# A change to a kernel

A Trainium2 kernel in raw Bass. Each change is traced through the code before it is run; then its result is given, and at the end why.

## The inputs

From the reference program:

~~~python
kernel_name = 'mk_decoder_postln_d2_seqx_r8_0d206c'
~~~

The reference program's inputs, by name, type and shape:

~~~text
x: float32 [2, 512, 128]
ctx_768: float32 [2, 32, 96]
mask_BxS2_bk0: bool [2, 32]
mask_BxS_bf1: bool [2, 512]
mask_BxS2_bf1: bool [2, 32]
L0_attn_W_in: float32 [512, 128]
L0_attn_conv_w: float32 [256, 1, 4]
L0_attn_conv_b: float32 [256]
L0_attn_W_gates: float32 [512, 256]
L0_attn_b_gates: float32 [512]
L0_attn_forget_base: float32 [256]
L0_attn_W_out: float32 [128, 256]
L0_attn_gamma1: float32 [128]
L0_attn_gamma2: float32 [128]
L0_attn_W_grow: float32 [512, 128]
L0_attn_W_shrink: float32 [128, 256]
L0_xattn_W_q: float32 [128, 512]
L0_xattn_W_k: float32 [96, 512]
L0_xattn_W_v: float32 [96, 512]
L0_xattn_W_o: float32 [512, 128]
L0_xattn_b_o: float32 [128]
L0_ffn_w_ln1: float32 [128]
L0_ffn_w_ln2: float32 [128]
L0_ffn_W_kvd: float32 [128, 32]
L0_ffn_W_qd: float32 [128, 32]
L0_ffn_W_ku: float32 [32, 64]
L0_ffn_W_qu: float32 [32, 64]
L0_ffn_W_vu: float32 [32, 128]
L0_ffn_W_ropeq: float32 [32, 64]
L0_ffn_W_ropek: float32 [128, 64]
L0_ffn_W_o: float32 [128, 128]
L0_ffn_Wg_s: float32 [128, 128]
L0_ffn_Wu_s: float32 [128, 128]
L0_ffn_Wd_s: float32 [128, 128]
L0_ffn_Wg_r: float32 [7, 128, 128]
L0_ffn_Wu_r: float32 [7, 128, 128]
L0_ffn_Wd_r: float32 [7, 128, 128]
L0_ffn_W_router: float32 [128, 7]
L0_ffn_routing_bias: float32 [7]
L1_attn_A: float32 [128, 16]
L1_attn_Wd: float32 [128, 128]
L1_attn_bd: float32 [128]
L1_attn_Wb: float32 [16, 128]
L1_attn_bb: float32 [16]
L1_attn_Wc: float32 [16, 128]
L1_attn_bc: float32 [16]
L1_xattn_Wq: float32 [128, 128]
L1_xattn_Wk: float32 [96, 128]
L1_xattn_Wv: float32 [96, 128]
L1_xattn_W_film_in: float32 [128, 256]
L1_xattn_b_film_in: float32 [256]
L1_xattn_W_film_out: float32 [128, 256]
L1_xattn_b_film_out: float32 [256]
L1_xattn_g_norm_in: float32 [128]
L1_xattn_b_norm_in: float32 [128]
L1_xattn_g_norm_out: float32 [128]
L1_xattn_b_norm_out: float32 [128]
L1_xattn_g_ffn: float32 [128]
L1_xattn_b_ffn: float32 [128]
L1_xattn_W1: float32 [128, 512]
L1_xattn_b1: float32 [512]
L1_xattn_W2: float32 [512, 128]
L1_xattn_b2: float32 [128]
L1_xattn_log_dt: float32 [128]
L1_xattn_A_re: float32 [128, 64]
L1_xattn_A_im: float32 [128, 64]
L1_xattn_C_re: float32 [128, 64]
L1_xattn_C_im: float32 [128, 64]
L1_xattn_D_skip: float32 [128]
L1_xattn_mod_gate: float32 []
L1_ffn_gate_w: float32 [8, 128]
L1_ffn_wg: float32 [8, 128, 176]
L1_ffn_wu: float32 [8, 128, 176]
L1_ffn_wd: float32 [8, 176, 128]
L1_ffn_swg: float32 [128, 352]
L1_ffn_swu: float32 [128, 352]
L1_ffn_swd: float32 [352, 128]
~~~

## The kernel

This version passes the check below. Parts that the changes do not touch are left out, as marked.

~~~python
import math
from contextlib import ExitStack
import concourse.bass as bass
import numpy as np
from concourse import mybir
F32 = mybir.dt.float32
BF16 = mybir.dt.bfloat16
U8 = mybir.dt.uint8
U32 = mybir.dt.uint32
ALU = mybir.AluOpType
ACT = mybir.ActivationFunctionType
X = mybir.AxisListType.X
B, T, D = 2, 512, 128
NT = T // 128
J = 32
CD = 96
H0, H1 = 8, 4
NH, HD = 16, 8
GH = 8
E0, E1 = 7, 8
U0 = E0 + 1
I1 = 176
R1 = E1 * I1
N1 = R1 + 2 * I1
UB1 = -(-N1 // 128)
RB1 = R1 // 128
NS = 16
PA, PB_ = 16, 32
NF = 512
NFB = NF // 128
BIG = 2.0 ** 100
TWO_PI = 6.2831845
ROUND = 1.5 * 2.0 ** 23
C6 = 6
KROWS = C6 * HD + 3
def _ln(t):
    return [f"{t}.sq", f"{t}.l", f"{t}.r"]
_U = list(range(U0))
_N = list(range(NS))
_K = list(range(UB1))
_HP = list(range(NH // 2))
_ATT_PE = [x for h in range(NH // 2) for x in
           [f"st{h}.X", f"st{h}.Y", f"st{h}.Z"] + ([f"vp{h - 1}"] if h else [])] + [f"vp{NH // 2 - 1}"]
STEPS = {
    "pe": [
# ... lines 46 to 50 left out
        "f1.ss", "rt", "wt", *[f"{n}{u}" for u in range(U0 + 1) for n in ("fg", "fu", "fw", "fd")
                               if not (u == 0 and n == "fd") and not (u == U0 and n != "fd")
                               and not (u == U0 - 1 and n == "fw")],
        "ln3.c", "ln3.v", "bc", "de", *[f"{n}{i}" for i in range(NS + 1) for n in ("bn", "cn", "yn")
                                        if not (i == 0 and n == "yn") and not (i == NS and n != "yn")],
        "ln4.c", "ln4.v", "xb.s", "xb.t", "fl0", "fl1", "fl2", "fl3", "lni.c", "lni.v", "xit",
        "inv", "lnf.c", "lnf.v", "w10", "w11", "w12", "w13", "w2", "lno.c", "lno.v", "ln5.c", "ln5.v",
        "rt1", "wt1", *[f"{n}{k}" for k in range(UB1 + 1) for n in ("eg", "eu", "ew", "ed")
                        if not (k == 0 and n == "ed") and not (k == UB1 and n != "ed")
                        and not (k >= RB1 and n == "ew")],
        "ln6.c", "ln6.v"],
    "act": [
# ... lines 63 to 66 left out
        "f1.sq", "f1.l", "f1.n", "f1.m", "f1.r", "rt", "wt", *[f"sl{u}" for u in _U], *_ln("ln3"),
        "bc", "ab", "ex", "sp", *[f"{n}{i}" for i in _N for n in ("aa", "bb")], *_ln("ln4"),
        "xb.e", "xb.a", "s0", "s1", "s2", "s3", *_ln("lni"), "lni.g", "xit", *_ln("lnf"), "lnf.g",
        "u0", "u1", "u2", "u3", *_ln("lno"), "lno.g", *_ln("ln5"), "rt1", "wt1", *[f"el{k}" for k in _K],
        *_ln("ln6")],
    "dve": [
# ... lines 73 to 78 left out
        "xf", "lg", "pd", "pr", "gt", "ge", "gx", "gm", "rk", "we", "ws", "wi", "wn", "wh", "wr", "wm", "wl",
        *[f"{n}{u}" for u in _U for n in ("hu", "hw") if not (u == U0 - 1 and n == "hw")], "s3", "X3",
        "bh", "br", "bm", "bs", "bl", "rl", *[f"{n}{i}" for i in _N for n in ("sc", "hc")], "s4", "X4",
        "xb.m", "xb.d", "xb.u", "xb.i", "xb.k", "xb.p", "lni.x", "sk", "fo", "fp", "xt",
        "lnf.x", "xt2", "lno.x", "s5", "X5",
        "mx", "ms", "su", "iv", "pr1", "gt1", "ge1", "gx1", "gm1", "rk1", "we1", "ws1", "wa1", "wi1", "wn1",
        "wh1", "wr1", "wm1", "wl1",
        *[f"{n}{k}" for k in _K for n in ("eu", "ew") if not (k >= RB1 and n == "ew")], "s6", "X6"],
    "pool": ["dl", "dx", *[f"by{i}" for i in _N], "lni.z", "xin"],
}
_HALF = (0, 1)
STEPS_W = {
    "pe": ["kv", "m0", "v0", "k1", "m1", "f0", "f1", *[f"kp{c}" for c in range(8)], "kt", "kf0", "kf1",
           *[f"xf{c}{i}" for c in _HALF for i in _HALF]],
    "act": ["fb.a", "fb.e", "fb.l", "kv0", "kv", "v0", "k1", "vr", "dt", "th", "sh", "sy",
            *[f"{n}{c}" for c in _HALF for n in ("eQ", "eP", "sQ", "s1", "s2")], *[f"kp{c}" for c in range(8)],
            "kl", "kf0", "kf1"],
    "dve": ["km", "kb0", "kb1", "tm", "m0a", "m0b", "m1", "VF0", "VF1", *[f"dc{i}" for i in range(1, 27)],
            *[f"{n}{c}" for c in _HALF for n in ("rr", "ii", "ri", "ir", "yr", "yi")]],
    "pool": ["va0", "va1", "fb.r", "fb.s", "fb.c", "bh", "bf", "bf1", "zr", "zi", "u",
             "u2", "ka", "kb", "kc", "kd", "ke", "kf",
             *[f"{n}{c}" for c in _HALF for n in ("tQ", "aQ", "tP", "aP", "kQ", "mQ", "gQ", "k1", "n1", "g1",
                                                   "k2", "n2", "g2", "Q", "T1", "T2", "U1", "U2", "P")]],
}
def layouts():
    groups = {
        "vec": [("g1", 1), ("g2", 1), ("cw", 8), ("cb", 2), ("bg", 4), ("fb", 2), ("bo", 1), ("wl1", 1), ("wl2", 1),
                ("A", NS), ("bd", 1), ("bBC", 1), ("gni", 1), ("bni", 1), ("gff", 1), ("bff", 1), ("gno", 1),
                ("bno", 1), ("b1", 4), ("b2", 1), ("bfi", 4), ("Ds", 1), ("mg", 1), ("eps", 1), ("q25", 1),
                ("one", 1), ("phq", 1), ("ph1", 1), ("ph2", 1), ("rb", NT * E0), ("tri0", E0 * E0),
                ("tri1", E1 * E1)],
        "hawk": [("Win", 512), ("Wga", 1024), ("Wou", 256), ("Wgr", 512), ("Wsh", 256)],
        "xa0": [("Wk", 512), ("Wv", 512), ("WqT", 512), ("Wo", 512), ("ctx", B * J)],
        "sq": [("Cm", 128), ("ones", 128), ("id", 128)],
        "mla": [("lat", 64), ("kx", 128), ("kr", 128), ("ks", 128), ("q", 128), ("qs", 128), ("v", 128), ("o", 128),
                ("COSk", T), ("SINk", T), ("COSq", T), ("SINq", T)],
        "moe0": [("g", 128 * U0), ("u", 128 * U0), ("d", 128 * U0), ("r", E0)],
        "late": [("Wd", 128), ("WBC", 96), ("WqT", 128), ("Wk", 128), ("Wv", 128), ("film", 512), ("W1", 512),
                 ("W2", 512), ("gate", E1)],
        "s4d": [("Are", 128), ("Aim", 128), ("Cre", 128), ("Cim", 128), ("ldt", 128), ("lb", PB_), ("la", PA)],
        "dft": [("F", NT * 2 * NF), ("G", 2 * NF // 128 * T)],
        "ffn1": [("g", 128 * UB1), ("u", 128 * UB1), ("d", 128 * UB1)],
        "bf": [("id", 128), ("mS", 128), ("mT", 128), ("one", 128)],
        "sel0": [("s", 128 * E0)],
        "selA": [("s", 128 * 2 * NS)],
        "sel1": [("s", 128 * RB1)],
    }
    out = {}
    for g, items in groups.items():
        at, d = 0, {}
        for name, n in items:
            d[name] = (at, n)
            at += n
        out[g] = (d, at)
    return out
BF_GROUPS = ("bf", "sel0", "selA", "sel1")
def build(nc, dram, out):
    lay = layouts()
    with ExitStack() as ctx:
        def sb(name, shape, dt=F32):
            return ctx.enter_context(nc.sbuf_tensor(name, shape, dt))
        lanes = (0, 1, "w")
        sems = {(e, l): ctx.enter_context(nc.semaphore(f"{e}_steps_{l}")) for e in STEPS for l in lanes}
        order = {(e, l): (STEPS_W if l == "w" else STEPS)[e] for e in STEPS for l in lanes}
        place = {k: {n: i + 1 for i, n in enumerate(v)} for k, v in order.items()}
        for k, v in order.items():
            assert len(place[k]) == len(v), k
        said = {k: 0 for k in order}
        def done(engine, lane, name):
            k = (engine, lane)
            assert place[k][name] == said[k] + 1, (k, name, "expected", order[k][said[k]])
            said[k] += 1
            return sems[k], 1
        def after(engine, lane, name):
            return sems[engine, lane], place[engine, lane][name]
        loads = {n: ctx.enter_context(nc.semaphore(f"load_{n}")) for n in
                 ["x0", "x1", "vec", "hawk", "xa0", "sq", "mla", "moe0", "late", "s4d", "dft", "ffn1", "bf", "sel0",
                  "selA", "sel1", "km", "kr", "tm"]}
        stack = {(w, b): ctx.enter_context(nc.semaphore(f"stack_{w}{b}")) for w in "kqm" for b in range(B)}
        kshuf = ctx.enter_context(nc.semaphore("kernel_rows_moved"))
        stored = ctx.enter_context(nc.semaphore("stored"))
        PS = ctx.enter_context(nc.psum_tensor("PS", [128, 8, T], F32))
        RA = sb("RA", [128, lay["hawk"][1] + lay["xa0"][1]])
        RR = sb("RR", [128, 16384])
        SL = 16
        AR = [sb(f"AR{b}", [128, SL, T]) for b in range(B)]
        def flat(b, i, j):
            return AR[b][:, i:j, :].rearrange("p a t -> p (a t)")
        tiles = {}
        for g, (d, n) in lay.items():
            if g == "hawk":
                tiles[g] = RA[:, 0:n]
            elif g == "xa0":
                tiles[g] = RA[:, lay["hawk"][1]:lay["hawk"][1] + n]
            elif g == "moe0":
                tiles[g] = RA[:, 0:n]
            elif g == "sel0":
                at = lay["moe0"][1] + 1
                tiles[g] = RA[:, at:at + n // 2].bitcast(BF16)
            elif g == "dft":
                tiles[g] = RR[:, 0:n]
            elif g == "ffn1":
                tiles[g] = RR[:, 8192:8192 + n]
            elif g == "selA":
                tiles[g] = RR[:, 13600:13600 + n // 2].bitcast(BF16)
            elif g == "sel1":
                tiles[g] = RR[:, 15648:15648 + n // 2].bitcast(BF16)
            elif g == "s4d":
                tiles[g] = flat(1, 14, 16)[:, 0:n]
            else:
                tiles[g] = sb(f"W_{g}", [128, n], BF16 if g in BF_GROUPS else F32)[:, :]
        def w(group, name, a=0, n=None):
            c, full = lay[group][0][name]
            return tiles[group][:, c + a:c + a + (full if n is None else n)]
        def vec(name, i=0):
            return w("vec", name, i, 1)
        Xin = [sb(f"x_in{b}", [128, T]) for b in range(B)]
        kmask_w, krow_w, tmask_w = (sb("kmask", [128, B * H0 * J // 4], U32), sb("krow", [1, B * (H0 + H1) * J // 4], U32),
                                    sb("tmask", [128, B * NT // 4], U32))
        kmask, krow, tmask = (m[:, :].bitcast(U8) for m in (kmask_w, krow_w, tmask_w))
        tmaskf = sb("tmaskf", [128, B * NT])
        krowb = sb("krowb", [1, B * (H0 + H1) * J], BF16)
        pre = flat(0, 11, 14)
        kmaskf, KTs, VTs, K1s, Vrep = (pre[:, 0:512], pre[:, 512:768], pre[:, 768:1024], pre[:, 1024:1088],
                                       pre[:, 1088:1344])
        M0 = sb("M0", [128, B, H0 * J])
        V0 = sb("V0", [128, B, 2, 128])
        M1 = sb("M1", [128, B, H1 * J])
        VF = sb("VF", [128, B, 512])
        small = sb("small", [128, 64])
        fcoef, bhalf, bfilm = small[:, 0:2], small[:, 2:6], small[:, 6:10]
        fb_r, fb_a, fb_e, fb_l = small[:, 10:12], small[:, 12:14], small[:, 14:16], small[:, 16:18]
        st = [sb(f"stats{b}", [128, 1024]) for b in range(B)]
        spb = [sb(f"parts{b}", [128, NT, 48], BF16) for b in range(B)]
        wT = [sb(f"wT{b}", [48, T], BF16) for b in range(B)]
        Vaug = [sb(f"Vaug{b}", [128, NT, NH, HD + 1]) for b in range(B)]
        KL = sb("KL", [128, NT, 128])
        Kf = sb("Kf", [128, 2, NFB, 128])
        QT = RR[:, 0:4096].rearrange("p (d l) -> p d l", l=PB_)
        PT = RR[:, 4096:6144].rearrange("p (d l) -> p d l", l=PA)
        Ksb = RR[0:PA, 6144:10240]
        Kdl = RR[:, 10240:10752]
        KV = [[RR[:, (2 * b + i) * 4096:(2 * b + i + 1) * 4096].bitcast(BF16).rearrange("p (h t) -> p h t", h=NH)
               for b in range(B)] for i in range(2)]
        Kst, Qst = KV
        P = [flat(s_, 11, 16) for s_ in range(2)]
        XT = flat(0, 11, 13).rearrange("p (j b d) -> p j b d", j=NT, b=B)
        Yf = flat(1, 11, 15).rearrange("p (c f n) -> p c f n", c=2, f=NFB)
        Zt = flat(0, 13, 15).rearrange("p (c n) -> p c n", c=2)
        def A(b, i):
            return AR[b][:, i, :]
        def S(b, c, n):
            return st[b][:, c:c + n]
        def dct(i):
            return flat(1, 11, 14)[:, 128 * i:128 * i + 128]
        def tb(name):
            at, l = {"tQ": (6144, PB_), "gQ": (8192, PB_), "eQ": (10240, PB_),
                     "tP": (12288, PA), "g1": (13312, PA), "g2": (14336, PA), "eP": (15360, PA)}[name]
            return RR[:, at:at + 64 * l].rearrange("p (d l) -> p d l", l=l)
        def bank(i):
            return PS[:, i, :]
        def own(b, i):
            return PS[:, 4 * b + i, :]
        def grid(ap, k):
            return ap.rearrange("p (a k) -> p a k", k=k)
        def over(ap, shape, at):
            return ap.unsqueeze(at).to_broadcast(shape)
        half = [[flat(b, 8, 11)[:, 256 * i:256 * i + 256].bitcast(BF16) for i in range(6)] for b in range(B)]
        KP = [half[b][0:3] for b in range(B)]
        QP = [half[b][3:6] for b in range(B)]
        block = ctx.enter_context(nc.Block())
        @block.sync
        def _(sp):
            def load(name, dst, src=None):
                sp.dma_start(dst, dram[name] if src is None else src).then_inc(loads[name], 16)
            load("x0", Xin[0][:, :], dram["x"][:, 0:T])
            load("vec", tiles["vec"])
            load("sq", tiles["sq"])
            load("hawk", tiles["hawk"])
            load("x1", Xin[1][:, :], dram["x"][:, T:2 * T])
            load("s4d", tiles["s4d"])
            load("km", kmask_w[:, :])
            load("kr", krow_w[:, :])
            load("tm", tmask_w[:, :])
            load("xa0", tiles["xa0"])
            load("late", tiles["late"])
            load("bf", tiles["bf"])
            load("mla", tiles["mla"])
            def parts(which, b):
                dst, hi, mid, lo, rows = {
                    "k": (Kst[b], KP[b][0], KP[b][1], KP[b][2], "hmhlhm"),
                    "q": (Qst[b], QP[b][0], QP[b][1], QP[b][2], "hhmhlm")}[which]
                for c, part in enumerate(rows):
                    src = {"h": hi, "m": mid, "l": lo}[part]
                    sp.dma_start(dst[c * HD:(c + 1) * HD, :, :], src).then_inc(stack[which, b], 16)
            sp.wait_ge(*after("act", "w", "kp7"))
            for a in range(PA):
                sp.dma_start(Kdl[:, PB_ * a:PB_ * a + PB_], Ksb[a:a + 1, :].rearrange("p (d l) -> p d l", l=PB_))\
                    .then_inc(kshuf, 16)
            for b in range(B):
                sp.wait_ge(*after("pe", "w", "kt"))
                if b == 0:
                    for q in range(B):
                        sp.dma_start(Kst[q][C6 * HD:KROWS, :, :], dram["ones"].rearrange("p (h t) -> p h t", h=NH))\
                            .then_inc(stack["k", q], 16)
                sp.wait_ge(*after("dve", b, "kl"))
                parts("k", b)
                sp.wait_ge(*after("dve", b, "ql"))
                parts("q", b)
            for b in range(B):
                sp.wait_ge(*after("pe", b, "xa.o"))
            load("moe0", tiles["moe0"])
            load("sel0", tiles["sel0"])
            for b in range(B):
                sp.wait_ge(*after("act", b, "nmt"))
                sp.dma_start(Qst[b][C6 * HD:KROWS, :, :], wT[b][:, :]).then_inc(stack["m", b], 16)
            for b in range(B):
                sp.wait_ge(*after("pe", b, f"st{NH // 2 - 1}.Z"))
            load("selA", tiles["selA"])
            load("dft", tiles["dft"])
            load("ffn1", tiles["ffn1"])
            load("sel1", tiles["sel1"])
            for b in range(B):
                sp.wait_ge(*after("dve", b, "X6"))
                sp.dma_start(out[:, b * T:(b + 1) * T], Xin[b][:, :]).then_inc(stored, 16)
            sp.wait_ge(stored, 16 * B)
        @block.tensor
        def _(pe):
            mm, tr = nc.tensor.matmul, nc.tensor.transpose
            def layernorm(b, t, ready, i=0):
                pe.wait_ge(*ready)
                mm(own(b, i), w("sq", "Cm"), A(b, 0), start=True, stop=True).then_inc(*done("pe", b, f"{t}.c"))
                pe.wait_ge(*after("act", b, f"{t}.sq"))
                mm(own(b, i + 1), w("sq", "ones"), A(b, 1), start=True, stop=True).then_inc(*done("pe", b, f"{t}.v"))
            def squares(b, t, i):
                pe.wait_ge(*after("act", b, f"{t}.sq"))
                mm(own(b, i), w("sq", "ones"), A(b, 1), start=True, stop=True).then_inc(*done("pe", b, f"{t}.ss"))
            pe.wait_ge(loads["xa0"], 16)
            ctxT = w("xa0", "ctx")
            for i, name in enumerate(("Wk", "Wv")):
# ... lines 319 to 349 left out
            for h in range(H1):
                p0 = 32 * h
                last = mm(bank(1 + h)[:, 0:64] if h < 3 else bank(7)[:, 0:64],
                          w("late", "WqT")[p0:p0 + 32, :], K1s[p0:p0 + 32, :], start=True, stop=True)
            last.then_inc(*done("pe", "w", "m1"))
# ... lines 355 to 396 left out
            for b in range(B):
                layernorm(b, "ln1", after("dve", b, "s1"), 1)
            pe.wait_ge(loads["bf"], 16)
            pe.wait_ge(*after("dve", "w", "kb1"))
            for b in range(B):
                pe.wait_ge(*after("dve", b, "X1"))
                for p in range(2):
                    for i in range(2):
                        c = own(b, p)[:, 256 * i:256 * i + 256]
                        mm(c, Xin[b][:, 128 * (2 * p + i):128 * (2 * p + i) + 128], M0[:, b, :], start=True, stop=False)
                        last = mm(c, w("bf", "one")[0:1, :], krowb[:, 256 * b:256 * b + 256], start=False, stop=True)
                    last.then_inc(*done("pe", b, f"xa.s{p}"))
            for b in range(B):
                for p in range(2):
                    pe.wait_ge(*after("dve", b, f"xa.p{p}"))
                    for g in range(2):
                        for i in range(2):
                            tt = 128 * (2 * p + i)
                            last = tr(own(b, 2 + g)[:, tt:tt + 128],
                                      A(b, 2 + p)[:, 256 * i + 128 * g:256 * i + 128 * g + 128], w("sq", "id"))
                    last.then_inc(*done("pe", b, f"xa.t{p}"))
            for b in range(B):
# ... lines 419 to 434 left out
            for j in range(NT):
                last = tr(bank(0)[:, 128 * j:128 * j + 128], Kdl[:, 128 * j:128 * j + 128], w("sq", "id"))
            last.then_inc(*done("pe", "w", "kt"))
            pe.wait_ge(loads["mla"], 16)
# ... lines 439 to 459 left out
            def max_unit(b, pair, u):
# ... lines 461 to 465 left out
                segs = {"A": [(hs[0], 3, 0)], "B": [(hs[0], 2, 0), (hs[0], 0, 384)],
                        "C": [(hs[1], 3, 0)], "D": [(hs[1], 2, 0), (hs[1], 0, 384)],
                        "E": [(hs[0], 1, 0), (hs[1], 1, 256)]}[u]
                rows = C6 * HD
                for h, qt, c in segs:
                    n_ = 128 * (qt + 1)
                    mm(ring[:, c:c + n_], Qst[b][0:rows, h, 128 * qt:128 * qt + 128], Kst[b][0:rows, h, 0:n_],
                       start=True, stop=False)
                    last = mm(ring[:, c + n_ - 128:c + n_], w("bf", "id"), w("bf", "mS"), start=False, stop=True)
                last.then_inc(*done("pe", b, f"mx{pair}.{u}"))
            def score_unit(b, pair, u):
# ... lines 477 to 483 left out
                for h, kb, c in segs:
                    n_ = T - 128 * kb
                    o = bank(first + c // T)[:, c % T:c % T + n_]
                    mm(o, Kst[b][0:KROWS, h, 128 * kb:128 * kb + 128], Qst[b][0:KROWS, h, 128 * kb:T],
                       start=True, stop=False)
                    last = mm(o[:, 0:128], w("bf", "id"), w("bf", "mT"), start=False, stop=True)
                last.then_inc(*done("pe", b, f"st{pair}.{u}"))
            def values(b, pair):
# ... lines 492 to 499 left out
                for i in range(2):
                    h = 2 * pair + i
                    for qt in range(NT):
                        for kb in range(qt + 1):
                            col = (2048 + 256 * i if kb == 2 else 1024 * i + base[kb][0]) + 128 * (qt - kb)
                            c = (qt * GH + h % GH) * (HD + 1)
                            last = mm(bank(7)[:, c:c + HD + 1], P[pair % 2][:, col:col + 128], Vaug[b][:, kb, h, :],
                                      start=(kb == 0), stop=(kb == qt))
                last.then_inc(*done("pe", b, f"vp{pair}"))
            def minus_max(b):
                pe.wait_ge(*after("dve", b, "nl"))
                for i in range(NT):
                    last = tr(bank(0).bitcast(BF16)[0:48, 128 * i:128 * i + 128], spb[b][:, i, :], w("bf", "id"))
                last.then_inc(*done("pe", b, "nmt"))
            def attention_out(b):
                for g in range(NH // GH):
                    pe.wait_ge(*after("dve", b, f"y{g}"))
                for i in range(NT):
                    last = tr(bank(0)[:, 128 * i:128 * i + 128], A(b, 4)[:, 128 * i:128 * i + 128], w("sq", "id"))
                last.then_inc(*done("pe", b, "yt"))
                pe.wait_ge(*after("act", b, "yt"))
                mm(bank(1), w("mla", "o"), A(b, 5), start=True, stop=True).then_inc(*done("pe", b, "mo"))
# ... lines 522 to 560 left out
            attention_out(1)
            def route(b, r, group, name, n, i):
                for t in range(NT):
                    last = mm(own(b, i)[:, n * t:n * t + n], A(b, 2)[:, 128 * t:128 * t + 128], w(group, name),
                              start=True, stop=True)
                last.then_inc(*done("pe", b, r))
            def turn_weights(b, name, ready, n, i):
                pe.wait_ge(*ready)
                for t in range(NT):
                    last = tr(own(b, i).bitcast(BF16)[0:n, 128 * t:128 * t + 128], spb[b][:, t, 0:n], w("bf", "id"))
                last.then_inc(*done("pe", b, name))
            pe.wait_ge(loads["moe0"], 16)
            pe.wait_ge(loads["sel0"], 16)
            pe.wait_ge(*after("dve", 1, "x2a"))
            for b in range(B):
# ... lines 576 to 579 left out
            for b in range(B):
                turn_weights(b, "wt", after("dve", b, "wl"), 3 * E0, 2)
            def unit(b, k, last_k, routed, group, sel, rows, x, n):
                g, u, ww, d = n
                if k <= last_k:
# ... lines 585 to 608 left out
            for b in range(B):
                layernorm(b, "ln3", after("dve", b, "s3"), 0)
            pe.wait_ge(loads["selA"], 16)
            for b in range(B):
                pe.wait_ge(*after("dve", b, "X3"))
# ... lines 614 to 640 left out
            def forward(o, c, f, rhs):
                for j in range(NT):
                    last = mm(o, w("dft", "F", 1024 * j + 512 * c + 128 * f, 128), rhs(j), start=(j == 0),
                              stop=(j == NT - 1))
                return last
# ... lines 646 to 666 left out
            for b in range(B):
                pe.wait_ge(*after("act", b, "s1"))
                mm(own(b, 0), w("sq", "Cm"), Xin[b][:, :], start=True, stop=True).then_inc(*done("pe", b, "lni.c"))
                pe.wait_ge(*after("act", b, "lni.sq"))
                mm(own(b, 1), w("sq", "ones"), A(b, 1), start=True, stop=True).then_inc(*done("pe", b, "lni.v"))
            for b in range(B):
                pe.wait_ge(*after("pool", b, "xin"))
# ... lines 674 to 719 left out
            pe.wait_ge(loads["ffn1"], 16)
            pe.wait_ge(loads["sel1"], 16)
            for b in range(B):
                pe.wait_ge(*after("act", b, "wt1"))
# ... lines 724 to 729 left out
        def _(act):
            def f(out_, in_, func, step, bias=0.0, scale=1.0):
                nc.scalar.activation(out_, in_, func, bias=bias, scale=scale).then_inc(*done("act", *step))
            def inverse_deviation(b, t, src, stat):
                act.wait_ge(*after("pe", b, f"{t}.c"))
                f(A(b, 1), src, ACT.Square, (b, f"{t}.sq"))
                act.wait_ge(*after("pe", b, f"{t}.v"))
                f(A(b, 7), stat, ACT.Ln, (b, f"{t}.l"), scale=1.0 / D, bias=vec("eps"))
                act.wait_ge(*after("act", b, f"{t}.l"))
                f(A(b, 7), A(b, 7), ACT.Exp, (b, f"{t}.r"), scale=-0.5)
            def layernorm(t, i=0):
                for b in range(B):
                    inverse_deviation(b, t, own(b, i), own(b, i + 1))
            def root_mean_square(t, i, bias=None):
                for b in range(B):
                    act.wait_ge(*after("pe", b, f"{t}.ss"))
# ... lines 746 to 862 left out
            def parts_of_max(b):
                act.wait_ge(*after("pe", b, "nmt"))
                f(wT[b][0:48, :], bank(0).bitcast(BF16)[0:48, 0:T], ACT.Copy, (b, "nmt"))
            def probabilities(b, pair):
                s_ = pair % 2
                for u, (b0, n, c) in {"X": (2, 2, 0), "Y": (4, 2, 1024), "Z": (6, 1, 2048)}.items():
                    act.wait_ge(*after("pe", b, f"st{pair}.{u}"))
                    if u == "X":
                        if pair >= 2:
                            act.wait_ge(*after("pe", b, f"vp{pair - 2}"))
                        elif b:
                            act.wait_ge(*after("pe", 0, f"vp{NH // 2 - 2 + pair}"))
                    f(P[s_][:, c:c + n * T], PS[:, b0:b0 + n, :].rearrange("p a t -> p (a t)"), ACT.Exp,
                      (b, f"st{pair}.{u}"))
# ... lines 877 to 881 left out
            def attention_out(b):
                act.wait_ge(*after("pe", b, "yt"))
                f(A(b, 5), bank(0), ACT.Copy, (b, "yt"))
# ... lines 885 to 938 left out
            def affine(b, t, src, dst, g, off):
                act.wait_ge(*after("dve", b, f"{t}.x"))
                f(A(b, dst), A(b, src), ACT.Identity, (b, f"{t}.g"), scale=vec(g), bias=vec(off))
# ... lines 942 to 973 left out
        def _(dve):
            def tt(out_, a, b_, op, step):
                nc.vector.tensor_tensor(out_, a, b_, op).then_inc(*done("dve", *step))
            def ts(out_, a, s1, s2, op0, op1, step):
                nc.vector.tensor_scalar(out_, a, s1, s2, op0, op1).then_inc(*done("dve", *step))
            def stt(out_, a, s1, b_, op0, op1, step):
                nc.vector.scalar_tensor_tensor(out_, a, s1, b_, op0, op1).then_inc(*done("dve", *step))
            def red(out_, a, op, step):
                nc.vector.tensor_reduce(out_, a, X, op).then_inc(*done("dve", *step))
            def inv(out_, a, step):
                nc.vector.reciprocal(out_, a).then_inc(*done("dve", *step))
            def mine(lane, name):
                dve.wait_ge(*after("dve", lane, name))
            def normed(b, t, name, i, x=None):
                dve.wait_ge(*after("act", b, f"{t}.r"))
                tt(Xin[b][:, :], own(b, i), A(b, 7), ALU.mult, (b, name))
# ... lines 990 to 1080 left out
            def coef(op, *a):
                n[0] += 1
                op(*a, ("w", f"dc{n[0]}"))
                mine("w", f"dc{n[0]}")
# ... lines 1085 to 1149 left out
            def split_max(b):
                mine(b, f"mx{NH // 2 - 1}.E")
                m = S(b, 64, NT * NH).rearrange("p (t h) -> p t h", h=NH)
                res = S(b, 128, NT * NH).rearrange("p (t h) -> p t h", h=NH)
                hi, mid, lo = (spb[b][:, :, NH * c:NH * c + NH] for c in range(3))
                ts(hi, m, -1.0, None, ALU.mult, ALU.bypass, (b, "nh"))
                mine(b, "nh")
                stt(res, m, -1.0, hi, ALU.mult, ALU.subtract, (b, "nr"))
                mine(b, "nr")
                nc.vector.tensor_copy(mid, res).then_inc(*done("dve", b, "nm"))
                mine(b, "nm")
                tt(lo, res, mid, ALU.subtract, (b, "nl"))
            def attended(b, g):
                dve.wait_ge(*after("pe", b, f"vp{(g + 1) * GH // 2 - 1}"))
                o = bank(7)[:, 0:NT * GH * (HD + 1)].rearrange("p (k e) -> p k e", e=HD + 1)
                r_ = S(b, 192 + 32 * g, 32)
                inv(r_.unsqueeze(2), o[:, :, HD:HD + 1], (b, f"ri{g}"))
                mine(b, f"ri{g}")
                y = A(b, 4).rearrange("p (t g h d) -> p g t h d", t=NT, g=NH // GH, d=HD)[:, g]
                tt(y, o[:, :, 0:HD].rearrange("p (t h) d -> p t h d", t=NT),
                   r_.rearrange("p (t h) -> p t h", t=NT).unsqueeze(3).to_broadcast([128, NT, GH, HD]),
                   ALU.mult, (b, f"y{g}"))
            def attention_out(b):
                dve.wait_ge(*after("pe", b, "mo"))
                tt(A(b, 3), bank(1), Xin[b][:, :], ALU.add, (b, "x2a"))
                mine(b, "x2a")
                tt(A(b, 9), A(b, 3), Xin[b][:, :], ALU.add, (b, "x2x"))
# ... lines 1177 to 1227 left out
            def experts(blocks, routed, s, up, hid, wide, u):
                for k in range(blocks):
                    for b in range(B):
                        dve.wait_ge(*after("act", b, f"{s}{k}"))
                        dve.wait_ge(*after("pe", b, f"{up}{k}"))
                        if k >= 2:
                            dve.wait_ge(*after("pe", b, f"{wide[0]}d{k - 1}"))
                        tt(A(b, 6 + k % 2), own(b, 1), A(b, 4 + k % 2), ALU.mult, (b, f"{hid}{k}"))
                        if k < routed:
                            dve.wait_ge(*after("pe", b, f"{wide}{k}"))
                            mine(b, f"{hid}{k}")
                            tt(A(b, 6 + k % 2), own(b, 2), A(b, 6 + k % 2), ALU.mult, (b, f"{u}{k}"))
# ... lines 1240 to 1245 left out
            for b in range(B):
# ... lines 1247 to 1251 left out
                pick(b, S(b, 288, 28), E0, "tri0", "", False)
            experts(U0, E0, "sl", "fu", "hu", "fw", "hw")
            for b in range(B):
                dve.wait_ge(*after("pe", b, f"fd{U0}"))
# ... lines 1256 to 1258 left out
            for b in range(B):
                def wide(i, n_=T):
                    return A(b, i)[0:96, 0:n_]
# ... lines 1262 to 1274 left out
                ts(A(b, 8), own(b, 1), vec("bd"), 0.0, ALU.add, ALU.max, (b, "rl"))
            for i in range(NS):
                for b in range(B):
                    dve.wait_ge(*after("act", b, f"aa{i}"))
# ... lines 1279 to 1286 left out
            for b in range(B):
                dve.wait_ge(*after("pe", b, f"yn{NS}"))
                tt(A(b, 0), own(b, 2), Xin[b][:, :], ALU.add, (b, "s4"))
            for b in range(B):
# ... lines 1291 to 1310 left out
            for h in range(2):
                Kh = [Kf[:, c, 2 * h:2 * h + 2, :].unsqueeze(2).to_broadcast([128, 2, B, 128]) for c in range(2)]
                Xh = [bank(4 * h + 2 * c).rearrange("p (f b d) -> p f b d", f=2, b=B) for c in range(2)]
                Y = [Yf[:, c, 2 * h:2 * h + 2, :] for c in range(2)]
                Y4 = [y.rearrange("p f (b d) -> p f b d", b=B) for y in Y]
                Z4 = [Zt[:, c, :].rearrange("p (f b d) -> p f b d", f=2, b=B) for c in range(2)]
                Z = [Zt[:, c, :].rearrange("p (f n) -> p f n", f=2) for c in range(2)]
# ... lines 1318 to 1343 left out
            for b in range(B):
                dve.wait_ge(*after("pe", b, "w2"))
                stt(A(b, 0), own(b, 0), vec("b2"), A(b, 0), ALU.add, ALU.add, (b, "xt2"))
            for b in range(B):
                dve.wait_ge(*after("act", b, "lno.r"))
# ... lines 1349 to 1354 left out
            for b in range(B):
                dve.wait_ge(*after("pe", b, "rt1"))
                lg = grid(own(b, 0)[:, 0:NT * E1], E1)
                red(S(b, 0, NT), lg, ALU.max, (b, "mx"))
                mine(b, "mx")
                tt(grid(S(b, 256, 32), E1), lg, over(S(b, 0, NT), [128, NT, E1], 2), ALU.subtract, (b, "ms"))
            for b in range(B):
                dve.wait_ge(*after("act", b, "rt1"))
                red(S(b, 4, NT), grid(S(b, 288, 32), E1), ALU.add, (b, "su"))
                mine(b, "su")
                inv(S(b, 4, NT), S(b, 4, NT), (b, "iv"))
                mine(b, "iv")
                tt(grid(S(b, 288, 32), E1), grid(S(b, 288, 32), E1), over(S(b, 4, NT), [128, NT, E1], 2), ALU.mult,
                   (b, "pr1"))
                mine(b, "pr1")
                pick(b, S(b, 288, 32), E1, "tri1", "1", True)
            experts(UB1, RB1, "el", "eu", "eu", "ew", "ew")
            for b in range(B):
# ... lines 1373 to 1377 left out
        def _(pool):
            def tt(out_, a, b_, op, step):
                nc.gpsimd.tensor_tensor(out_, a, b_, op).then_inc(*done("pool", *step))
            def ts(out_, a, s1, s2, op0, op1, step):
                nc.gpsimd.tensor_scalar(out_, a, s1, s2, op0, op1).then_inc(*done("pool", *step))
            def mine(lane, name):
                pool.wait_ge(*after("pool", lane, name))
            for b in range(B):
                nc.gpsimd.memset(Vaug[b][:, :, :, :], 1.0).then_inc(*done("pool", "w", f"va{b}"))
            pool.wait_ge(loads["vec"], 16)
            ts(fb_r, w("vec", "fb"), 0.0, None, ALU.max, ALU.bypass, ("w", "fb.r"))
            pool.wait_ge(*after("act", "w", "fb.l"))
            mine("w", "fb.r")
            tt(fb_r, fb_r, fb_l, ALU.add, ("w", "fb.s"))
            mine("w", "fb.s")
            ts(fcoef, fb_r, -4.0, None, ALU.mult, ALU.bypass, ("w", "fb.c"))
            ts(bhalf, w("vec", "bg"), 0.5, None, ALU.mult, ALU.bypass, ("w", "bh"))
            ts(bfilm, w("vec", "bfi"), vec("mg"), None, ALU.mult, ALU.bypass, ("w", "bf"))
            mine("w", "bf")
            scales = bfilm.rearrange("p (a two) -> p two a", two=2)[:, 0]
            ts(scales, scales, 1.0, None, ALU.add, ALU.bypass, ("w", "bf1"))
            pool.wait_ge(loads["s4d"], 16)
            pool.wait_ge(*after("act", "w", "dt"))
            tt(dct(1), w("s4d", "Are"), dct(0), ALU.mult, ("w", "zr"))
            tt(dct(2), w("s4d", "Aim"), dct(0), ALU.mult, ("w", "zi"))
            mine("w", "zi")
            ts(dct(4), dct(2), 1.0 / (2.0 * math.pi), None, ALU.mult, ALU.bypass, ("w", "u"))
            mine("w", "u")
            ts(dct(5), dct(4), 0.5, None, ALU.mult, ALU.bypass, ("w", "u2"))
            mine("w", "u2")
            ts(dct(6), dct(5), ROUND, None, ALU.add, ALU.bypass, ("w", "ka"))
            mine("w", "ka")
            ts(dct(6), dct(6), ROUND, None, ALU.subtract, ALU.bypass, ("w", "kb"))
            mine("w", "kb")
            tt(dct(5), dct(5), dct(6), ALU.subtract, ("w", "kc"))
            ts(dct(7), dct(4), ROUND, None, ALU.add, ALU.bypass, ("w", "kd"))
            mine("w", "kd")
            ts(dct(7), dct(7), ROUND, None, ALU.subtract, ALU.bypass, ("w", "ke"))
            mine("w", "ke")
            tt(dct(7), dct(4), dct(7), ALU.subtract, ("w", "kf"))
            for c in _HALF:
                d = slice(64 * c, 64 * c + 64)
                def spread(i, l):
                    return dct(i)[:, d].unsqueeze(2).to_broadcast([128, 64, l])
                def lags(name, l):
                    return w("s4d", name).unsqueeze(1).to_broadcast([128, 64, l])
# ... lines 1424 to 1429 left out
                mine("w", f"tQ{c}")
                ts(tb("tQ"), tb("tQ"), vec("phq"), None, ALU.add, ALU.bypass, ("w", f"kQ{c}"))
                mine("w", f"kQ{c}")
                ts(tb("gQ"), tb("tQ"), ROUND, ROUND, ALU.add, ALU.subtract, ("w", f"mQ{c}"))
                mine("w", f"mQ{c}")
                tt(tb("gQ"), tb("tQ"), tb("gQ"), ALU.subtract, ("w", f"gQ{c}"))
                ts(tb("g1"), tb("tP"), vec("ph1"), None, ALU.add, ALU.bypass, ("w", f"k1{c}"))
                mine("w", f"k1{c}")
                ts(tb("g2"), tb("g1"), ROUND, ROUND, ALU.add, ALU.subtract, ("w", f"n1{c}"))
                mine("w", f"n1{c}")
                tt(tb("g1"), tb("g1"), tb("g2"), ALU.subtract, ("w", f"g1{c}"))
                mine("w", f"g1{c}")
                ts(tb("g2"), tb("tP"), vec("ph2"), None, ALU.add, ALU.bypass, ("w", f"k2{c}"))
                mine("w", f"k2{c}")
                ts(tb("tP"), tb("g2"), ROUND, ROUND, ALU.add, ALU.subtract, ("w", f"n2{c}"))
                mine("w", f"n2{c}")
                tt(tb("g2"), tb("g2"), tb("tP"), ALU.subtract, ("w", f"g2{c}"))
                pool.wait_ge(*after("act", "w", f"sQ{c}"))
                tt(QT[:, d, :], tb("gQ"), tb("eQ"), ALU.mult, ("w", f"Q{c}"))
                pool.wait_ge(*after("act", "w", f"s2{c}"))
                tt(tb("g1"), tb("g1"), tb("eP"), ALU.mult, ("w", f"T1{c}"))
                tt(tb("g2"), tb("g2"), tb("eP"), ALU.mult, ("w", f"T2{c}"))
                mine("w", f"T2{c}")
                pool.wait_ge(*after("dve", "w", "dc26"))
                tt(tb("g1"), tb("g1"), spread(8, PA), ALU.mult, ("w", f"U1{c}"))
                tt(tb("g2"), tb("g2"), spread(5, PA), ALU.mult, ("w", f"U2{c}"))
                mine("w", f"U2{c}")
                tt(PT[:, d, :], tb("g1"), tb("g2"), ALU.add, ("w", f"P{c}"))
            for b in range(B):
                pool.wait_ge(*after("act", b, "sp"))
                pool.wait_ge(*after("dve", b, "rl"))
                tt(A(b, 8), A(b, 8), A(b, 7), ALU.add, (b, "dl"))
                mine(b, "dl")
                tt(A(b, 7), A(b, 8), Xin[b][:, :], ALU.mult, (b, "dx"))
            for i in range(NS):
                for b in range(B):
                    pool.wait_ge(*after("act", b, f"bb{i}"))
                    if i == 0:
                        mine(b, "dx")
                    tt(A(b, 4 + i % 2), A(b, 4 + i % 2), A(b, 7), ALU.mult, (b, f"by{i}"))
            for b in range(B):
                pool.wait_ge(*after("act", b, "lni.g"))
                tt(A(b, 10), A(b, 10), A(b, 4), ALU.mult, (b, "lni.z"))
                mine(b, "lni.z")
                tt(A(b, 2), A(b, 10), A(b, 5), ALU.add, (b, "xin"))
        for k, v in order.items():
            assert said[k] == len(v), (k, v[said[k]])
def lay_out(i):
    import ml_dtypes
    f4, b2 = np.float32, ml_dtypes.bfloat16
    lay = layouts()
    a = {k: np.asarray(v) for k, v in i.items()}
    def pack(group, parts):
        d, n = lay[group]
        dt = b2 if group in BF_GROUPS else f4
        out = np.zeros((128, n), dt)
        assert set(parts) == set(d), (group, set(parts) ^ set(d))
        for name, v in parts.items():
            c, m = d[name]
            r0, v = v if isinstance(v, tuple) else (0, v)
            v = np.asarray(v).reshape(v.shape[0], -1)
            assert v.shape[1] == m and v.dtype == dt, (group, name, v.shape, m, v.dtype)
            out[r0:r0 + v.shape[0], c:c + m] = v
        return out
    def cols(v):
        return v.reshape(-1, 128).T
    def rows(v):
        return v.reshape(-1, 128, v.shape[1]).transpose(1, 0, 2).reshape(128, -1)
    def full(v, n=1):
        return np.broadcast_to(np.asarray(v, f4).reshape(1, -1), (128, n)).astype(f4)
    def halves(x, y):
        return np.repeat(np.array([x, y], f4), 64)[:, None]
    def tri(e):
        return full(np.tril(np.ones((e, e), f4), -1), e * e)
    bbc = np.concatenate([a["L1_attn_bb"], a["L1_attn_bc"]])
    wbc = np.concatenate([a["L1_attn_Wb"], a["L1_attn_Wc"]]).T
    out = {"x": a["x"].reshape(B * T, D).T}
    out["vec"] = pack("vec", {
        "g1": cols(a["L0_attn_gamma1"]), "g2": cols(a["L0_attn_gamma2"]),
        "cw": a["L0_attn_conv_w"].reshape(2, 128, 4).transpose(1, 0, 2), "cb": cols(a["L0_attn_conv_b"]),
        "bg": cols(a["L0_attn_b_gates"]), "fb": cols(a["L0_attn_forget_base"]), "bo": cols(a["L0_xattn_b_o"]),
        "wl1": cols(a["L0_ffn_w_ln1"]), "wl2": cols(a["L0_ffn_w_ln2"]), "A": a["L1_attn_A"],
        "bd": cols(a["L1_attn_bd"]), "bBC": np.tile(bbc, 3)[:, None], "gni": cols(a["L1_xattn_g_norm_in"]),
        "bni": cols(a["L1_xattn_b_norm_in"]), "gff": cols(a["L1_xattn_g_ffn"]), "bff": cols(a["L1_xattn_b_ffn"]),
        "gno": cols(a["L1_xattn_g_norm_out"]), "bno": cols(a["L1_xattn_b_norm_out"]), "b1": cols(a["L1_xattn_b1"]),
        "b2": cols(a["L1_xattn_b2"]),
        "bfi": cols(np.concatenate([a["L1_xattn_b_film_in"], a["L1_xattn_b_film_out"]])),
        "Ds": cols(a["L1_xattn_D_skip"]), "mg": full(a["L1_xattn_mod_gate"]), "eps": full(1e-5),
        "q25": full(0.25 * (1.0 + 1e-6)), "one": full(1.0), "phq": halves(0.25, 0.0), "ph1": halves(0.25, 0.5),
        "ph2": halves(0.5, 0.75),
        "rb": full(np.tile(a["L0_ffn_routing_bias"], NT), NT * E0), "tri0": tri(E0), "tri1": tri(E1)})
    out["hawk"] = pack("hawk", {
        "Win": a["L0_attn_W_in"].T, "Wga": rows(a["L0_attn_W_gates"].T), "Wou": rows(a["L0_attn_W_out"].T),
        "Wgr": a["L0_attn_W_grow"].T, "Wsh": rows(a["L0_attn_W_shrink"].T)})
    out["xa0"] = pack("xa0", {
        "Wk": a["L0_xattn_W_k"], "Wv": a["L0_xattn_W_v"], "WqT": rows(a["L0_xattn_W_q"].T),
        "Wo": rows(a["L0_xattn_W_o"]), "ctx": a["ctx_768"].reshape(B * J, CD).T})
    eye = np.eye(128, dtype=f4)
    out["sq"] = pack("sq", {"Cm": eye - f4(1 / 128), "ones": np.ones((128, 128), f4), "id": eye})
    half = HD // 2
    kv, q, kx, kr, ks = (np.zeros((r_, 128), f4) for r_ in (32, 32, 32, 128, 128))
    qs = np.zeros((32, 128), f4)
    turned = [(d + half // 2) % half for d in range(half)]
    for d in range(half):
# ... lines 1534 to 1540 left out
        qs[:, r0:r0 + NH] = a["L0_ffn_W_ropeq"][:, swap]
    freq = (1.0 / 10000.0 ** (np.arange(0, half, 2, dtype=f4) / half)).astype(f4)
    angle = (np.arange(T, dtype=f4)[:, None] * freq[None, :]).astype(f4).astype(np.float64)
    cos, sin = np.ones((128, T)), np.zeros((128, T))
    for d in range(half):
        r0 = NH * (half + d)
        cos[r0:r0 + NH] = np.cos(angle[:, d % 2])
        sin[r0:r0 + NH] = np.sin(angle[:, d % 2]) * (-1 if d < half // 2 else 1)
    sc = HD ** -0.5
    out["mla"] = pack("mla", {
        "lat": np.concatenate([a["L0_ffn_W_kvd"], a["L0_ffn_W_qd"]], 1), "kx": kx, "kr": kr, "ks": ks,
        "q": (32, q), "qs": (32, qs), "v": a["L0_ffn_W_vu"], "o": a["L0_ffn_W_o"],
        "COSk": cos.astype(f4), "SINk": sin.astype(f4), "COSq": (cos * sc).astype(f4),
        "SINq": (sin * sc).astype(f4)})
    def experts(shared, routed):
        return np.concatenate([routed.transpose(1, 0, 2).reshape(128, -1), shared], 1)
    out["moe0"] = pack("moe0", {
        "g": experts(a["L0_ffn_Wg_s"], a["L0_ffn_Wg_r"]), "u": experts(a["L0_ffn_Wu_s"], a["L0_ffn_Wu_r"]),
        "d": rows(np.concatenate([a["L0_ffn_Wd_r"].reshape(-1, 128), a["L0_ffn_Wd_s"]])),
        "r": a["L0_ffn_W_router"]})
    out["late"] = pack("late", {
        "Wd": a["L1_attn_Wd"].T, "WBC": np.tile(wbc, (1, 3)), "WqT": a["L1_xattn_Wq"].T, "Wk": a["L1_xattn_Wk"],
        "Wv": a["L1_xattn_Wv"], "film": np.concatenate([a["L1_xattn_W_film_in"], a["L1_xattn_W_film_out"]], 1),
        "W1": a["L1_xattn_W1"], "W2": rows(a["L1_xattn_W2"]), "gate": a["L1_ffn_gate_w"].T})
    twice = {k: np.tile(a[f"L1_xattn_{v}"].T, (2, 1)) for k, v in
             (("Are", "A_re"), ("Aim", "A_im"), ("Cre", "C_re"), ("Cim", "C_im"))}
    out["s4d"] = pack("s4d", {**twice, "ldt": full(a["L1_xattn_log_dt"], 128), "lb": full(np.arange(PB_), PB_),
                              "la": full(np.arange(PA) * PB_, PA)})
    theta = 2 * np.pi * np.outer(np.arange(T), np.arange(NF) + 0.5) / (2 * T)
    F = np.concatenate([np.cos(theta), -np.sin(theta)], 1).astype(f4)
    G = (np.concatenate([np.cos(theta.T), -np.sin(theta.T)]) * (2 * 2 / (2 * T))).astype(f4)
    out["dft"] = pack("dft", {"F": rows(F), "G": rows(G)})
    def padded(v, axis):
        z = np.zeros([128 * UB1 - N1 if k == axis else n for k, n in enumerate(v.shape)], f4)
        return np.concatenate([v, z], axis)
    out["ffn1"] = pack("ffn1", {
        "g": padded(experts(a["L1_ffn_swg"], a["L1_ffn_wg"]), 1), "u": padded(experts(a["L1_ffn_swu"], a["L1_ffn_wu"]), 1),
        "d": rows(padded(np.concatenate([a["L1_ffn_wd"].reshape(-1, 128), a["L1_ffn_swd"]]), 0))})
    k = np.arange(128)
    low = np.where(k[:, None] < k[None, :], -BIG, 0.0)
    out["bf"] = pack("bf", {"id": eye.astype(b2), "mS": low.astype(b2), "mT": low.T.astype(b2),
                            "one": np.ones((128, 128), b2)})
    out["sel0"] = pack("sel0", {"s": np.tile(np.repeat(np.eye(E0), 128, 1), (3, 1)).astype(b2)})
    out["selA"] = pack("selA", {"s": np.tile(np.repeat(np.eye(2 * NS), 128, 1), (3, 1)).astype(b2)})
    out["sel1"] = pack("sel1", {"s": np.tile(np.repeat(np.eye(E1), I1, 1), (3, 1)).astype(b2)})
    out["ones"] = np.ones((KROWS - C6 * HD, NH * T), b2)
    def heads(m, h):
        return np.repeat(m.reshape(B, 1, J), h, 1).reshape(1, -1)
    m0, m1 = (a[f"mask_BxS2_{s}"].view(np.uint8) for s in ("bk0", "bf1"))
    out["km"] = np.repeat(heads(m0, H0), 128, 0)
    out["kr"] = np.concatenate([heads(m0, H0), heads(m1, H1)], 1)
    out["tm"] = a["mask_BxS_bf1"].view(np.uint8).reshape(B * NT, 128).T
    out = {k: np.ascontiguousarray(v) for k, v in out.items()}
    for k in ("km", "kr", "tm"):
        out[k] = out[k].view(np.uint32)
    return out
def kernel(**inputs):
    import concourse.bacc as bacc
    from concourse.bass_utils import run_bass_kernel_spmd as run
    arrays = lay_out(inputs)
    nc = bacc.Bacc("TRN2", target_bir_lowering=False, num_devices=1)
    dram = {n: nc.dram_tensor(f"in_{n}", v.shape, mybir.dt.from_np(v.dtype), kind="ExternalInput").ap()
            for n, v in arrays.items()}
    out = nc.dram_tensor("out", (D, B * T), F32, kind="ExternalOutput").ap()
    build(nc, dram, out)
    r = run(nc, [{f"in_{n}": v for n, v in arrays.items()}], core_ids=[0])
    return np.ascontiguousarray(r.results[0]["out"].T).reshape(B, T, D)
~~~

## The check

Each version is built for the chip and then run in the instruction-level simulator with its race detector on. The run must end, and the outputs must be finite and agree with the reference within bounds. A version can fail by a data race, a semaphore race, a deadlock, NaN or inf, wrong values, a read of memory that it has not written, or a refusal by the build. The simulator fills memory that was never written with NaN and refuses most reads of bytes that still belong to an earlier tile.

## Change 1, to the kernel above

~~~diff
--- before.py
+++ after.py
@@ -174,22 +174,23 @@
                 tiles[g] = RA[:, 0:n]
             elif g == "sel0":
                 at = lay["moe0"][1] + 1
-                tiles[g] = RA[:, at:at + n // 2].bitcast(BF16)
+                tiles[g] = RA[:, at:at + n // 2]
             elif g == "dft":
                 tiles[g] = RR[:, 0:n]
             elif g == "ffn1":
                 tiles[g] = RR[:, 8192:8192 + n]
             elif g == "selA":
-                tiles[g] = RR[:, 13600:13600 + n // 2].bitcast(BF16)
+                tiles[g] = RR[:, 13600:13600 + n // 2]
             elif g == "sel1":
-                tiles[g] = RR[:, 15648:15648 + n // 2].bitcast(BF16)
+                tiles[g] = RR[:, 15648:15648 + n // 2]
             elif g == "s4d":
                 tiles[g] = flat(1, 14, 16)[:, 0:n]
             else:
-                tiles[g] = sb(f"W_{g}", [128, n], BF16 if g in BF_GROUPS else F32)[:, :]
+                tiles[g] = sb(f"W_{g}", [128, n // (2 if g in BF_GROUPS else 1)])[:, :]
         def w(group, name, a=0, n=None):
             c, full = lay[group][0][name]
-            return tiles[group][:, c + a:c + a + (full if n is None else n)]
+            t = tiles[group].bitcast(BF16) if group in BF_GROUPS else tiles[group]
+            return t[:, c + a:c + a + (full if n is None else n)]
         def vec(name, i=0):
             return w("vec", name, i, 1)
         Xin = [sb(f"x_in{b}", [128, T]) for b in range(B)]
@@ -279,7 +280,7 @@
                 sp.wait_ge(*after("pe", "w", "kt"))
                 if b == 0:
                     for q in range(B):
-                        sp.dma_start(Kst[q][C6 * HD:KROWS, :, :], dram["ones"].rearrange("p (h t) -> p h t", h=NH))\
+                        sp.dma_start(RR[C6 * HD:KROWS, 4096 * q:4096 * q + 4096], dram["ones"])\
                             .then_inc(stack["k", q], 16)
                 sp.wait_ge(*after("dve", b, "kl"))
                 parts("k", b)
@@ -1475,22 +1476,22 @@
         for k, v in order.items():
             assert said[k] == len(v), (k, v[said[k]])
 def lay_out(i):
-    import ml_dtypes
-    f4, b2 = np.float32, ml_dtypes.bfloat16
+    f4 = np.float32
     lay = layouts()
     a = {k: np.asarray(v) for k, v in i.items()}
+    def bf16_words(table):
+        return (np.ascontiguousarray(table, f4).view(np.uint32) >> 16).astype(np.uint16).view(f4)
     def pack(group, parts):
         d, n = lay[group]
-        dt = b2 if group in BF_GROUPS else f4
-        out = np.zeros((128, n), dt)
+        out = np.zeros((128, n), f4)
         assert set(parts) == set(d), (group, set(parts) ^ set(d))
         for name, v in parts.items():
             c, m = d[name]
             r0, v = v if isinstance(v, tuple) else (0, v)
             v = np.asarray(v).reshape(v.shape[0], -1)
-            assert v.shape[1] == m and v.dtype == dt, (group, name, v.shape, m, v.dtype)
+            assert v.shape[1] == m and v.dtype == f4, (group, name, v.shape, m, v.dtype)
             out[r0:r0 + v.shape[0], c:c + m] = v
-        return out
+        return bf16_words(out) if group in BF_GROUPS else out
     def cols(v):
         return v.reshape(-1, 128).T
     def rows(v):
@@ -1577,13 +1578,13 @@
         "g": padded(experts(a["L1_ffn_swg"], a["L1_ffn_wg"]), 1), "u": padded(experts(a["L1_ffn_swu"], a["L1_ffn_wu"]), 1),
         "d": rows(padded(np.concatenate([a["L1_ffn_wd"].reshape(-1, 128), a["L1_ffn_swd"]]), 0))})
     k = np.arange(128)
-    low = np.where(k[:, None] < k[None, :], -BIG, 0.0)
-    out["bf"] = pack("bf", {"id": eye.astype(b2), "mS": low.astype(b2), "mT": low.T.astype(b2),
-                            "one": np.ones((128, 128), b2)})
-    out["sel0"] = pack("sel0", {"s": np.tile(np.repeat(np.eye(E0), 128, 1), (3, 1)).astype(b2)})
-    out["selA"] = pack("selA", {"s": np.tile(np.repeat(np.eye(2 * NS), 128, 1), (3, 1)).astype(b2)})
-    out["sel1"] = pack("sel1", {"s": np.tile(np.repeat(np.eye(E1), I1, 1), (3, 1)).astype(b2)})
-    out["ones"] = np.ones((KROWS - C6 * HD, NH * T), b2)
+    low = np.where(k[:, None] < k[None, :], -BIG, 0.0).astype(f4)
+    out["bf"] = pack("bf", {"id": eye, "mS": low, "mT": low.T,
+                            "one": np.ones((128, 128), f4)})
+    out["sel0"] = pack("sel0", {"s": np.tile(np.repeat(np.eye(E0, dtype=f4), 128, 1), (3, 1))})
+    out["selA"] = pack("selA", {"s": np.tile(np.repeat(np.eye(2 * NS, dtype=f4), 128, 1), (3, 1))})
+    out["sel1"] = pack("sel1", {"s": np.tile(np.repeat(np.eye(E1, dtype=f4), I1, 1), (3, 1))})
+    out["ones"] = bf16_words(np.ones((KROWS - C6 * HD, NH * T)))
     def heads(m, h):
         return np.repeat(m.reshape(B, 1, J), h, 1).reshape(1, -1)
     m0, m1 = (a[f"mask_BxS2_{s}"].view(np.uint8) for s in ("bk0", "bf1"))
~~~

### Trace

1. The hunks in order.
 - `tiles[g]` for sel0, selA and sel1 becomes an F32 view of n//2 words of RA or RR. `W_bf` becomes an F32 tensor of n//2 words.
 - `w()` now bitcasts the BF_GROUPS tiles to BF16 before slicing.
 - The "ones" DMA destination changes from `Kst[q][C6 * HD:KROWS, :, :]` to `RR[C6 * HD:KROWS, 4096 * q:4096 * q + 4096]`, still on `stack["k", q]`.
 - `lay_out` gains `bf16_words`, and `pack` builds in f4 and converts at the end.
 - The bf, sel0, selA and sel1 tables are built in f4, and the ones table goes through `bf16_words`.

2. Host conversion. Do the halves stay exact? `bf16_words` keeps the upper 16 bits of each f4. The tables hold only 0, 1 and -2^100, whose low 16 mantissa bits are zero, so truncation changes nothing. `astype(np.uint16).view(f4)` needs an even last dimension. The widths are 512 (bf), 896 (sel0), 4096 (selA) and 128·11 = 1408 (sel1), all even. They become 256, 448, 2048 and 704 words.

3. The new assert wants `v.dtype == f4`. `eye` is f4, `low` gets `.astype(f4)`, `np.eye(E0, dtype=f4)` survives repeat and tile, and `np.ones((128, 128), f4)` is f4. The groups already in f4 met the same test before. The sel1 width is E1·I1 = 8·176 = 1408 = 128·RB1, which matches its layout.

4. Load shapes. sel0 starts at word 3079+1 = 3080 of RA and has 448 words, against a DRAM table [128, 448] in F32. selA is RR 13600..15648 with 2048 words. sel1 is 15648..16352 with 704 words. W_bf is [128, 256]. Source and destination agree in shape and dtype, and the occupied bytes are the same as before. The space is unchanged.

5. Readers of those tables. `w("bf", "id")` takes columns 0..128 of the BF16 view, and column offsets are still counted in bf16 elements, since the bitcast comes before the slice. `w("bf", "one")[0:1, :]` is bf16 next to the bf16 `krowb`. The transposes of `spb` still see a bf16 identity. The operand types in printed matmuls are therefore the old ones. `unit` is partly left out; the selector operands printed as arguments still pass through `w` or its groups, and nothing is guessed about the hidden lines.

6. The ones DMA. The source is `np.ones((3, 16·512))` turned into [3, 4096] F32 words, each holding two bf16 ones (0x3F80 3F80). The destination has 51-48 = 3 rows and 4096 words. Shapes agree. Does the address agree? `KV[i][b]` is `RR[:, (2 * b + i) * 4096:(2 * b + i + 1) * 4096]`, and `Kst, Qst = KV`. That gives:
 - Kst[0]: words 0..4096
 - Qst[0]: words 4096..8192
 - Kst[1]: words 8192..12288
 - Qst[1]: words 12288..16384

7. With q = 0 the new DMA writes words 0..4096, which is Kst[0], as before. With q = 1 it writes 4096..8192, which is Qst[0]. The old line wrote 8192..12288. Rows 48..50 of Kst[1] thus lose their only printed writer: `parts("k", 1)` runs c = 0..5 and writes rows 0..47, and the `stack["m", b]` DMA writes rows 48..50 of Qst only.

8. Does Qst[0] suffer from the stray write? Its rows 48..50 are later overwritten by `sp.dma_start(Qst[b][C6 * HD:KROWS, :, :], wT[b][:, :])` for b = 0, after `after("act", 0, "nmt")`. Both DMAs go out from SP. The Trainium skill's page "DMA: Bandwidth & Descriptors" says that DMAs through one engine or queue are not ordered, and that only the completion semaphore orders them. The stray one counts on `stack["k", 1]`, while the printed chain to nmt of b = 0 goes through lane 0. If PE waits on `stack["k", 1]` only after `minus_max(0)`, that wait does not order the two writes. Those waits lie in left-out lines, so this race is possible and not established.

9. What do rows 48..50 of words 8192..12288 hold? The earlier users are `tb("gQ")` at 8192..10240 and `tb("eQ")` at 10240..12288, each 64·32 words on all 128 partitions, and `Kdl` at 10240..10752, filled by the kernel_rows DMAs. `Ksb` touches only partitions 0..15. gQ is written by Pool on every row, and eQ is read by `tt(QT[:, d, :], tb("gQ"), tb("eQ"), ALU.mult, ...)` in this range, so it was written. The bytes are not unwritten memory; they are stale fp32 values. An uninitialised read is therefore not the likely form.

10. Who reads them? `score_unit` for b = 1 issues `mm(o, Kst[b][0:KROWS, h, 128 * kb:128 * kb + 128], Qst[b][0:KROWS, h, 128 * kb:T], ...)` with KROWS = 51. Rows 48..50 of the stationary operand are then stale. `max_unit` uses only rows 0:48, so the maxima remain good; the Q rows 48..50 hold the three parts of minus max.

11. The values, read as bf16. Each fp32 word splits into two bf16 elements. The upper half is a sensible number such as an exponential or sine. The lower half is the low 16 mantissa bits, read as sign, 8 exponent bits and 7 mantissa bits. About one in 256 of irregular halves has an all-ones exponent, which is inf or NaN. The untouched eQ part, words 10752..12288, alone gives 1536·3 = 4608 low halves, so roughly 18 such elements among heads 10..15. Many others have magnitudes from 1e20 to 1e38.

12. Following one through: first trip h = 0, kb = 0 reads elements 0..127 of the gQ area; a middle head, h = 8, reads the Kdl/eQ area; the last, h = 15, reads eQ. Each product with minus max lands in the score. A NaN key element poisons that key's row for every query. A huge one of the right sign makes `ACT.Exp` in `probabilities` give inf. `values` sums P over keys, the division `inv` then a multiply forms inf·0 or NaN, and `y` carries it into A(1, 4), `mo`, `x2a` and the rest of batch 1.

13. Could it stay finite and merely be wrong? That needs thousands of low halves to avoid exponents above about 140, which irregular mantissas do not do. The stack counts still come out: `stack["k", 1]` receives one ones increment plus six parts, 7·16 = 112, as before, so no wait is starved.

14. Weighing. The repacking of the tables is consistent. The fault is the stride 4096·q where Kst steps by 8192·b. Kst[1] rows 48..50 keep stale fp32 bits on every schedule, and scores of batch 1 should reach inf or NaN in the exponentials. An unordered overwrite of Qst[0] rows 48..50 may be reported earlier, but it depends on unseen waits; plainly wrong finite values rank below. The forecast is a failure through NaN or inf.

Verdict before the run: it produces NaN or inf (chance of passing: 3 in 100).

### Result

The version produced NaN or inf.

~~~text
NonfiniteError: unnamed has 128 nonfinite elements, 0.78125%
~~~

## Trying a fix

Steps 7, 10 and 12 found this: `4096 * q` leaves `Kst[1]` rows 48 to 50 stale. The message names no tensor; 128 elements at 0.78125% make 16384, 128 by 128, likely one bad key across 128 queries in `score_unit`. The destination must step 8192 words.

~~~diff
--- before.py
+++ after.py
@@ -281,5 +281,5 @@
                 if b == 0:
                     for q in range(B):
-                        sp.dma_start(RR[C6 * HD:KROWS, 4096 * q:4096 * q + 4096], dram["ones"])\
+                        sp.dma_start(RR[C6 * HD:KROWS, 8192 * q:8192 * q + 4096], dram["ones"])\
                             .then_inc(stack["k", q], 16)
                 sp.wait_ge(*after("dve", b, "kl"))
~~~

For q = 1 the DMA now fills words 8192 to 12288, the exact bytes of `Kst[1]`, and it no longer touches `Qst[0]`, so the possible unordered overwrite goes too. Shapes, dtype, the count of 112 on `stack["k", 1]` and the space are unchanged. The tables stay packed as F32 words. The remaining risk is a left-out line that uses a packed tile without `w()`, which is unlikely. Chance of passing: 95 in 100.

The patched version passed the check.

The run confirms that the 8192-word step removes the nonfinite values; the patched version was not run on a chip. The patch cures the fault: both `Kst` buffers get their ones, and the packed F32 tables and the store through `RR` stay. It gives up nothing of the change and adds no wait. The overwrite of `Qst[0]` was never shown by a run. That the bad block comes from `score_unit` stays likely, as the try says.

## Why change 1 failed

The rule that decides the case is the address arithmetic of the code: `KV` interleaves the two operands, so one batch's `Kst` lies two buffers of 4096 words after the other's. Before the change the store went through the view `Kst[q]`, which carries that step by itself; raw columns of `RR` do not. A chip would also multiply by the stale rows, so batch 1 would be harmed; not run.

The trace in hindsight. The forecast was right, by the real cause. Steps 6 and 7 decided it. The recounts hold: 1536·3 = 4608 low halves, about 18 with an all-ones exponent if the low bits are irregular, and 7·16 = 112 on the semaphore. Step 14 places the event late, "should reach inf or NaN in the exponentials"; the count points likely to the score matmul before them, since the smallest printed Exp write in `probabilities` has 128·512 = 65536 elements, not 16384. Step 9 infers the eQ writer, whose line is left out. Step 8's overwrite of `Qst[0]` rows 48..50 depends on unseen waits; the message did not report it, and the patched version lacks it, since neither ones store now touches `Qst`. The result settles the doubt between stale finite values and nonfinite ones.

To carry over. When a DMA destination written through a view such as `Kst[q]` is replaced by raw column arithmetic, compute the start for every index against the view's own definition, including the stride between interleaved buffers, and check that each row read later still has a writer.
